# A change to a kernel

A Trainium2 kernel in raw Bass. Each change is traced through the code before it is run; then its result is given, and at the end why.

## The inputs

The reference program's inputs, by name, type and shape:

~~~text
L0_attn_x: float32 [4, 1024, 128]
L0_attn_W_in: float32 [128, 512]
L0_attn_conv_w: float32 [256, 4]
L0_attn_conv_b: float32 [256]
L0_attn_W_xproj: float32 [256, 40]
L0_attn_W_dt: float32 [8, 256]
L0_attn_b_dt: float32 [256]
L0_attn_A_log: float32 [256, 16]
L0_attn_D: float32 [256]
L0_attn_W_out: float32 [256, 128]
L0_ffn_wg: float32 [128, 8]
L0_ffn_w1: float32 [8, 128, 512]
L0_ffn_b1: float32 [8, 512]
L0_ffn_w2: float32 [8, 512, 128]
L0_ffn_b2: float32 [8, 128]
L1_attn_Wq: float32 [128, 128]
L1_attn_Wk: float32 [128, 128]
L1_attn_Wv: float32 [128, 128]
L1_attn_Wo: float32 [128, 128]
L1_attn_Wf1: float32 [128, 8]
L1_attn_Wf2: float32 [8, 128]
L1_attn_Wg1: float32 [128, 8]
L1_attn_Wg2: float32 [8, 128]
L1_attn_norm_weight: float32 [128]
L1_ffn_phi_w: float32 [2048, 128]
L1_ffn_phi_b: float32 [2048]
L1_ffn_expert_w: float32 [64, 128, 128]
L1_ffn_expert_b: float32 [64, 128]
~~~

## The kernel

This version passes the check below. Parts that the changes do not touch are left out, as marked.

~~~python
from contextlib import ExitStack
import numpy as np
import concourse.bass as bass
from concourse import mybir
F32 = mybir.dt.float32
BF16 = mybir.dt.bfloat16
U32 = mybir.dt.uint32
ALU = mybir.AluOpType
ACT = mybir.ActivationFunctionType
AX = mybir.AxisListType.X
P = 128
CHUNK = 512
EPS = 1e-5
LOWEST = -3.0e38
BATCH, TIME, D = 4, 1024, 128
TOKENS = BATCH * TIME
TILES = TOKENS // P
PER_BATCH = TIME // P
HALVES = TIME // CHUNK
CHUNKS = TOKENS // CHUNK
PER_CHUNK = CHUNK // P
E, K, H = 8, 2, 512
HB = H // P
CAP = K * (TOKENS // E)
SLOTS = E * CAP
ROW = D + 1
EC = CAP // CHUNK
FAR = float(1 << 20)
DI, DS, DCONV, RANK = 256, 16, 4, 8
DT = DI // P
CONV_PAD = DCONV - 1
LOW = 96 + RANK + 1
HEADS, HD = 16, 8
NEXP, PSLOT = 64, 32
SOFT = NEXP * PSLOT
ST = SOFT // P
EPT = P // PSLOT
NH = NEXP // 2
UNITS = 2 * TILES
RING = 4
HW = SOFT // 2
NA = 5
GROUP = 4
PUT = 8
ENGINES = 5
KEPT = (0, 2)
GROUPS = BATCH * DT
SCANS = GROUPS * DS
POOL_STATES, DVE_STATES = (1, 5, 7, 11, 15), (3, 9, 13)
TURNED_STATES, POOL_TERMS, DVE_TERMS = SCANS // 2, GROUPS * len(POOL_STATES), GROUPS * len(DVE_STATES)
NW = 6
YR = 4
SP = 4
NB = 4
ROUTES = ((0, 1), (1, 3), (3, 5), (5, 7), (7, 8))
R = len(ROUTES) + 1
CHOOSE, LOCATE = {2: 0, 4: 1, 6: 2}, {3: 0, 5: 1, 7: 2}
NKV = 8
ODD = 2
LEAD = 3
FIRST = 3
LAG = 3
WARM = 13
SLOT_BANKS = (1, 2, 3, 0)
LAST_TOKENS = ((TILES - 4, TILES - 2), (TILES - 2, TILES - 1), (TILES - 1, TILES))
BY_DVE, BY_POOL = (2, 6), (0, 1, 3, 4, 5, 7)
def build(nc, a, out, disp, ytok, bvals, vrows, lrows):
    with ExitStack() as ctx:
        def sb(name, shape, dt=F32):
            return ctx.enter_context(nc.sbuf_tensor(name, shape, dt))
        sems = {}
        def sem(name):
            if name not in sems:
                sems[name] = ctx.enter_context(nc.semaphore(name))
            return sems[name]
        def ds(start, size):
            return bass.ds(start, size)
        def repeat(eng, n, body):
            body(0, True)
            with eng.Fori(1, n) as i:
                body(i, False)
        X = sb("X", [P, TILES, D])
        XN = sb("XN", [P, TILES, ROW])
        XT = sb("XT", [P, BATCH, CONV_PAD + TIME])
        ps = ctx.enter_context(nc.psum_tensor("ps", [P, 8, CHUNK], F32))
        loads = [[], []]
        def resident(name, shape, src, dt=F32):
            t = sb("c_" + name, shape, dt)
            full = t[tuple(slice(None) for _ in shape)]
            loads[name not in ("ident", "rev", "wg", "row_id")].append((full, src))
            return t
        ident = resident("ident", [P, P], a["k_ident"])
        rev = resident("rev", [P, E], a["k_rev"])
        row_id = resident("row_id", [P, TILES], a["k_row_id"])
        wg = resident("wg", [P, E], a["L0_ffn_wg"])
        b1 = resident("b1", [P, E, HB], a["h_b1"])
        b2 = resident("b2", [P, E, D], a["L0_ffn_b2"].partition_broadcast(P))
        W_in = resident("W_in", [P, 2 * DI], a["L0_attn_W_in"])
        conv_w = resident("conv_w", [P, DT, DCONV], a["L0_attn_conv_w"].rearrange("(k p) n -> p k n", p=P))
        conv_b = resident("conv_b", [P, DT], a["h_conv_b"])
        W_x = resident("W_x", [P, DT, RANK + 2 * DS], a["L0_attn_W_xproj"].rearrange("(k p) n -> p k n", p=P))
        W_dt = resident("W_dt", [P, DI], a["h_W_dt"])
        A_log = resident("A_log", [P, DT, DS], a["L0_attn_A_log"].rearrange("(k p) n -> p k n", p=P))
        D_skip = resident("D_skip", [P, DT], a["h_D"])
        W_out = resident("W_out", [P, DT, D], a["L0_attn_W_out"].rearrange("(k p) n -> p k n", p=P))
        phiT = sb("c_phiT", [P, SOFT])
        center = resident("center", [P, P], a["k_center"])
        same_p = resident("same_p", [P, P], a["k_same_p"])
        Wq = resident("Wq", [P, D], a["L1_attn_Wq"])
        Wk = resident("Wk", [P, D], a["L1_attn_Wk"])
        Wv = resident("Wv", [P, D], a["L1_attn_Wv"])
        Wo = resident("Wo", [P, D], a["L1_attn_Wo"])
        Wfg1 = resident("Wfg1", [P, P], a["h_Wfg1"])
        Wfg2 = resident("Wfg2", [P, 2, D], a["h_Wfg2"])
        norm_w = resident("norm_w", [P, 1], a["h_norm_w"])
        head_mean = resident("head_mean", [P, P], a["k_head_mean"])
        tri = sb("tri", [P, P], BF16)
        row32 = sb("row32", [96, 32], BF16)
        onesb = sb("onesb", [P, P], BF16)
        mean_w = sb("mean_w", [P, P])
        segs = sb("segs", [P, 44 * E])
        eps = sb("eps", [P, 1])
        zero = sb("zero", [P, ROW])
        W_bc3 = sb("W_bc3", [P, DT, LOW])
        one_row = sb("one_row", [P, LOW], BF16)
        A_neg = sb("A_neg", [P, DT, DS])
        stats = sb("stats", [P, TILES, 6])
        ln_s = sb("ln_s", [P, 9, TILES])
        stage = sb("stage", [P, HALVES, CHUNK])
        ARENA = 120 * 256
        arena = sb("arena", [P, ARENA])
        class Cut:
            def __init__(self):
                self.at = 0
            def __call__(self, shape, dt=F32):
                n = int(np.prod(shape))
                words = n if dt != BF16 else (n + 1) // 2
                words = (words + 7) // 8 * 8
                assert self.at + words <= ARENA, (self.at + words, ARENA)
                t = arena[:, self.at:self.at + words]
                self.at += words
                if dt != F32:
                    t = t.bitcast(dt)
                t = t[:, 0:n]
                if len(shape) == 2:
                    t = t.rearrange("p (a b) -> p a b", b=shape[1])
                if len(shape) == 3:
                    t = t.rearrange("p (a b c) -> p a b c", b=shape[1], c=shape[2])
                return t
# ... lines 150 to 181 left out
        uc = cut([DT, BATCH, TIME])
# ... lines 183 to 326 left out
        def _(sp_):
# ... lines 328 to 330 left out
            def clear_wide(t, name):
                n = 8 * t.shape[1]
                sp_.dma_start(t.rearrange("(p a c) d -> p a (c d)", p=P, c=8),
                              blank[:, 0:n].unsqueeze(1).to_broadcast([P, SLOTS // P // 8, n])).then_inc(sem(name), 16)
            tokens_in(0)
            tokens_in(1)
            for dst, src in loads[0]:
                sp_.dma_start(dst, src).then_inc(sem("consts0"), 16)
            sp_.wait_ge(sem("prepared"), ZEROED)
            clear_wide(disp[0], "disp_zero")
            tokens_in(2)
            tokens_in(3)
            def clear(t, name):
                width = t.shape[1]
                sp_.dma_start(t.rearrange("(p a) d -> p a d", p=P),
                              zero[:, 0:width].unsqueeze(1).to_broadcast([P, SLOTS // P, width])).then_inc(sem(name), 16)
            for dst, src in loads[1]:
                sp_.dma_start(dst, src).then_inc(sem("consts1"), 16)
            def experts(m, k):
                dsp = disp[m].rearrange("(e c j p) d -> p (e c) j d", c=EC, j=PER_CHUNK, p=P)
                def weights(e, b):
                    sp_.dma_start(w1s[:, b, :], a["L0_ffn_w1"][ds(e, 1), :, :].rearrange("a d h -> (a d) h"))\
                        .then_inc(sem(f"w_in{b}"), 16)
                    sp_.dma_start(w2s[:, b, :, :], a["L0_ffn_w2"][ds(e, 1), :, :].rearrange("a (k p) d -> p (a k) d", p=P))\
                        .then_inc(sem(f"w_in{b}"), 16)
                weights(0, 0)
                weights(1, 1)
                if m == 0:
                    clear_wide(ytok[0], "ytok_zero")
                for g in range(TILES // PUT):
                    sp_.wait_ge(sem(f"put{g}"), 16 * K * PUT * (m + 1))
                if m == 1:
                    sp_.dma_start(XT[P - 1:P, :, CONV_PAD:], a["k_ones"]).then_inc(sem("x_one"), 16)
                def rows(chunk, c, turned):
                    if not below(turned, 1):
                        sp_.wait_ge(sem("d_T"), turned)
                        sp_.wait_ge(sem("y_at"), turned)
                    sp_.dma_start(dtile[:, c, :, :], dsp[:, ds(chunk, 1), :, :].rearrange("p a j d -> p (a j) d"))\
                        .then_inc(sem(f"d_in{c}"), 16)
                def pair(i, first, last=False):
                    for p in range(2):
                        if not (last and p == 1):
                            for c in range(EC):
                                rows(4 * i + 2 * p + 2 + c, c, 16 * m + 4 * i + 2 * p + c + 1)
                            if not (first and p == 0):
                                sp_.wait_ge(sem("l2"), done(m, 4 * i + 2 * p - 1))
                                weights(2 * i + p + 1, 1 - p)
                for c in range(EC):
                    rows(c, c, 0)
                pair(0, True)
                with sp_.Fori(1, E // 2 - 1) as i:
                    pair(i, False)
                pair(E // 2 - 1, False, True)
                for r in range(YR):
                    sp_.wait_ge(sem(f"y_put{r}"), 16 * PER_CHUNK * E // 2 * (m + 1))
                yv = ytok[m].rearrange("(p t q) d -> p t q d", p=P, q=K)
                for g in range(TILES // GROUP):
                    sp_.dma_start(yg[:, GROUP * g:GROUP * (g + 1), :, :], yv[:, GROUP * g:GROUP * (g + 1), :, :])\
                        .then_inc(sem(f"got{g}"), 16)
                if m == 1:
                    stage_end(sp_, k + 1)
            experts(0, 0)
            sp_.wait_ge(sem("gated"), CHUNKS)
            clear(disp[1], "disp_zero")
            clear(ytok[1], "ytok_zero")
            for v in range(CHUNKS):
                sp_.wait_ge(sem("dts"), 2 * (v + 1))
                sp_.dma_start(bvals[:, CHUNK * v:CHUNK * (v + 1)], BCf[:, CHUNK * v:CHUNK * (v + 1)]).then_inc(sem("stored"), 16)
            sp_.wait_ge(sem("stored"), 16 * CHUNKS)
            sp_.wait_ge(sem("x_ps"), CHUNKS)
            for g in range(SCANS):
                b, d, n = unit(g)
                if g >= NB:
                    sp_.wait_ge(sem("scan_in"), g + 1 - NB)
                sp_.dma_start(Bs[:, g % NB, :], bvals[n, TIME * b:TIME * (b + 1)].partition_broadcast(P)).then_inc(sem(f"row_in{g % NB}"), 16)
                if n in POOL_STATES:
                    i = nth(g, POOL_STATES)
                    if i >= 2:
                        sp_.wait_ge(sem("term_pool"), i - 1)
                    else:
                        sp_.wait_ge(sem("delta"), DT * (CHUNKS - 1 + i))
                    sp_.dma_start(Cs[:, i % 2, :], bvals[DS + n, TIME * b:TIME * (b + 1)].partition_broadcast(P)).then_inc(sem(f"Cs{i % 2}"), 16)
            sp_.wait_ge(sem("scan_sum"), SCANS)
            sp_.dma_start(phiT[:, :], a["h_phi_wT"]).then_inc(sem("consts1"), 16)
            stage_end(sp_, 2)
            sp_.wait_ge(sem("phi_ps"), 4)
            sp_.dma_start(phiT[P - 1:P, :], a["L1_ffn_phi_b"].rearrange("(a e) -> a e", a=1)).then_inc(sem("consts1"), 16)
            experts(1, 2)
            def soft(s):
                ebs = a["L1_ffn_expert_b"].rearrange("(s j) h -> j s h", j=EPT)
                def expert_weights(i):
                    if i < ST:
                        sp_.dma_start(We[:, EPT * i:EPT * (i + 1), :],
                                      a["L1_ffn_expert_w"][EPT * i:EPT * (i + 1), :, :].rearrange("n d h -> d n h")).then_inc(sem("we"), 16)
                    elif i < ST + EPT:
                        j = i - ST
                        sp_.dma_start(eb[PSLOT * j:PSLOT * (j + 1), :, :], ebs[j].partition_broadcast(PSLOT)).then_inc(sem("we"), 16)
                def load_rows(t):
                    q = t % len(Lt)
                    for u in (2 * t, 2 * t + 1):
                        sp_.wait_ge(sem(f"got{u % RING}"), stored_rows(s, u))
                    if t >= len(Lt):
                        sp_.wait_ge(sem("turned"), TURNED_STATES + 2 * (TILES * s + t - len(Lt) + 1))
                    elif q in (1, 2):
                        sp_.wait_ge(sem("xns"), TILES * s + TILES // 2 * q)
                    elif q == 3:
                        sp_.wait_ge(sem("Ed"), UNITS * (s + 1))
                        sp_.wait_ge(sem("Es"), UNITS * (s + 1))
                        sp_.wait_ge(sem("mD"), UNITS * (s + 1))
                        for r in range(RING):
                            sp_.wait_ge(sem(f"got{r}"), stored_rows(s, UNITS - 1))
                    sp_.dma_start(Lt[q], lrows[P * t:P * (t + 1), :]).then_inc(sem(f"row_in{q}"), 16)
                for u in range(UNITS):
                    sp_.wait_ge(sem("Lc"), UNITS * s + u + 1)
                    sp_.dma_start(lrows[P * (u // 2):P * (u // 2 + 1), HW * (u % 2):HW * (u % 2 + 1)], Lc[:, u % RING, :])\
                        .then_inc(sem(f"got{u % RING}"), 16)
                    if u % 3 == 2:
                        expert_weights(u // 3)
                    if u == UNITS // 2 + PER_BATCH:
                        load_rows(0)
                        load_rows(1)
                for t in range(2, TILES):
                    load_rows(t)
            soft(0)
            for b in range(BATCH):
                for h in range(HALVES):
                    half = slice(CHUNK * h, CHUNK * (h + 1))
                    sp_.wait_ge(sem("v_s"), 2 * b + h + 1)
                    sp_.dma_start(vrows[b][:, half], v_s[:, b % 2, half]).then_inc(sem(f"got{2 * b + h}"), 16)
                for h in range(HALVES):
                    sp_.wait_ge(sem(f"got{2 * b + h}"), value_rows_stored(2 * b + h))
                rows_by_v = vrows[b].rearrange("(h v) t -> v h t", v=HD)
                for v in range(HD):
                    n = HD * b + v
                    if n >= NB:
                        sp_.wait_ge(sem("scan_in"), SCANS + n + 1 - NB)
                    sp_.dma_start(vb[n % NB], rows_by_v[v].unsqueeze(1).to_broadcast([HEADS, HD, TIME]))\
                        .then_inc(sem(f"row_in{n % NB}"), 16)
                    if n == HD - 1:
                        sp_.wait_ge(sem("Y"), TILES)
                        sp_.dma_start(head_sum, a["k_head_sum"]).then_inc(sem("head_sum"), 16)
            sp_.wait_ge(sem("kq_ps"), 4 * BATCH)
            sp_.dma_start(XT[P - 1:P, :, CONV_PAD:], a["k_ones"]).then_inc(sem("x_one"), 16)
            sp_.wait_ge(sem("ln_XT"), 8 * 6)
            soft(1)
            rows_out = out.rearrange("b (j p) d -> p (b j) d", p=P)
            for c in range(CHUNKS - 1):
                sp_.wait_ge(sem("s_add"), CHUNKS + c + 1)
                sp_.dma_start(rows_out[:, 4 * c:4 * (c + 1), :], X[:, 4 * c:4 * (c + 1), :]).then_inc(sem("stored"), 16)
            for j, (t0, t1) in enumerate(LAST_TOKENS):
                sp_.wait_ge(sem("s_add"), 2 * CHUNKS + j)
                sp_.dma_start(rows_out[:, t0:t1, :], X[:, t0:t1, :]).then_inc(sem("stored"), 16)
            sp_.wait_ge(sem("stored"), 16 * (2 * CHUNKS - 1 + len(LAST_TOKENS)))
        @block.gpsimd
        def _(pool):
            pool.memset(onesb[:, :], 1.0).then_inc(sem("ones"), 1)
            pool.memset(mean_w[:, :], 1.0 / P).then_inc(sem("ones"), 1)
            pool.memset(segs[:, :], 1.0).then_inc(sem("ones"), 1)
            pool.wait_ge(sem("ones"), 3)
            for n in (PER_CHUNK, 2 * PER_CHUNK, TILES):
                pool.memset(segments(n).rearrange("p (e t) -> p e t", t=n)[:, :, 0:1], 0.0).then_inc(sem("ones"), 1)
            pool.memset(eps[:, :], EPS).then_inc(sem("ones"), 1)
            def experts(m, k):
                pool.wait_ge(sem("disp_zero"), 16 * (m + 1))
                for q, r, c0, c1 in [(0, r, *ROUTES[r]) for r in range(R - 1)] + [(1, R - 1, 0, CHUNKS)]:
                    hold(pool, sem("slots"), R * m + r + 1)
# ... lines 497 to 606 left out
            def query_term(n):
                if n % HD == 0:
                    pool.wait_ge(sem("kq"), 4 * (n // HD + 1))
                pool.wait_ge(sem("scan"), SCANS + n + 1)
                pool.tensor_tensor(kv[n % NKV], kv[n % NKV], q_s[:, n // HD % 2, :], ALU.mult).then_inc(sem("term_pool"), 1)
# ... lines 612 to 620 left out
            for n in range(HD * BATCH):
# ... lines 622 to 624 left out
                if v in BY_POOL:
                    query_term(n)
# ... lines 627 to 634 left out
        def _(act):
# ... lines 636 to 676 left out
            def first_taps(v, h):
                for d in range(DT):
                    hold(act, sem("u_sb"), DT * v + d + 1)
                    if not below(v, 1):
                        hold(act, sem("uc"), DT * (v - 1) + d + 1)
# ... lines 682 to 736 left out
            def project(b, first):
                for h in range(HALVES):
# ... lines 739 to 748 left out
                    for d in range(DT):
                        hold(act, sem(f"conv{d}"), v + 1)
                        act.activation(uc[:, d, ds(b, 1), CHUNK * h:CHUNK * (h + 1)].rearrange("p a t -> p (a t)"), cacc[:, d, :],
                                       ACT.Silu, bias=conv_b[:, d:d + 1]).then_inc(sem("uc"), 1)
# ... lines 753 to 778 left out
            def skip(q):
                b, d = q // DT, q % DT
                if q:
                    act.wait_ge(sem("yz"), q)
                act.activation(pbank(6, 2), uc[:, d, b, :], ACT.Copy, scale=D_skip[:, d:d + 1]).then_inc(sem("scan_fill"), 1)
# ... lines 784 to 806 left out
            for g in range(0, SCANS, 2):
# ... lines 808 to 812 left out
                if g >= DS and g % DS == 4 and g // DS + 1 < GROUPS:
# ... lines 814 to 1011 left out
            def query_bank(b):
                act.wait_ge(sem("kq"), 4 * (b + 1))
                if b:
                    act.wait_ge(sem("term_dve"), DVE_TERMS + len(BY_DVE) * b)
# ... lines 1016 to 1103 left out
        def _(dve):
# ... lines 1105 to 1324 left out
            dve.wait_ge(sem("uc"), DT * CHUNKS)
            dve.wait_ge(sem("delta"), DT * (CHUNKS - 2))
            def steps_times_u(q):
                b, d = q // DT, q % DT
                dve.tensor_tensor(dtu[:, q % 2, :], dlt[d][:, TIME * b:TIME * (b + 1)], uc[:, d, b, :], ALU.mult)\
                    .then_inc(sem("dtu"), 1)
            def spread_steps_times_u(q):
# ... lines 1332 to 1334 left out
                dve.tensor_tensor(dtu[:, q % 2, :], pbank(0, 2), uc[:, d, b, :], ALU.mult).then_inc(sem("dtu"), 1)
# ... lines 1336 to 1344 left out
            def gated(q):
                b, d = q // DT, q % DT
                dve.wait_ge(sem("scan_sum"), DS * (q + 1))
                dve.tensor_tensor(uc[:, d, b, :], pbank(6, 2), zs[:, d, b, :], ALU.mult).then_inc(sem("yz"), 1)
# ... lines 1349 to 1351 left out
            for g in range(0, SCANS, 2):
# ... lines 1353 to 1356 left out
                if q and g % DS == 6 and q + 1 < GROUPS:
# ... lines 1358 to 1371 left out
            gated(GROUPS - 1)
# ... lines 1373 to 1451 left out
                        ln_statistics(4, c, c % 2)
                def slot_scale(h):
                    dve.wait_ge(sem("slot_r"), 2 * s + h + 1)
                    dve.tensor_tensor(slotA[:, 1024 * h:1024 * (h + 1)], slotA[:, 1024 * h:1024 * (h + 1)],
                                      slotB[:, 1024 * h:1024 * (h + 1)], ALU.mult).then_inc(sem("slot_n"), 1)
                def fill_second(p):
                    dve.wait_ge(sem("mS"), CHUNKS * s + 1)
                    dve.wait_ge(sem("Ec"), 2 * first + p + 1)
                    dve.tensor_copy(pbank(2 * p, 2).rearrange("p (a b) -> p a b", b=P),
                                    mS[:, P:2 * P].unsqueeze(1).to_broadcast([P, ST // 2, P])).then_inc(sem("fill"), 1)
                slot_scale(0)
                fill_second(0)
                fill_second(1)
                slot_scale(1)
                tree(0)
                tree(1)
                weigh(0)
                for g in SLOT_BANKS:
                    dve.wait_ge(sem("Yt_ps"), 4 * s + SLOT_BANKS.index(g) + 1)
                    if g == SLOT_BANKS[0]:
                        dve.wait_ge(sem("we"), 16 * (ST + EPT) * (s + 1))
                        for r in range(RING):
                            dve.wait_ge(sem(f"got{r}"), stored_rows(s, UNITS - 1))
                    dve.tensor_tensor(Yt[:, 4 * g:4 * (g + 1), :], pbank(4 + g).rearrange("p (s h) -> p s h", h=D),
                                      eb[:, 4 * g:4 * (g + 1), :], ALU.add).then_inc(sem("Yt"), 1)
                tree(2)
                for t in range(FIRST, TILES):
                    weigh(t - 2)
                    c, step = (t - PER_CHUNK - LAG) // PER_CHUNK, (t - PER_CHUNK - LAG) % PER_CHUNK
                    if c >= 0 and step == 0:
                        add_and_measure(c)
                    if s == 0 and c >= 0 and step == 1:
                        ln_apply(4, c, c % 2)
                    tree(t)
                weigh(TILES - 2)
                if s == 0:
                    ln_apply(4, CHUNKS - 2, 0)
                weigh(TILES - 1)
                if s:
                    for t0, t1 in LAST_TOKENS:
                        residual(t0, t1)
                    return
                silu_kq(0, 0)
                scan(0)
                scan(1)
                add_and_measure(CHUNKS - 1)
                scan(2)
                ln_apply(4, CHUNKS - 1, 1)
                scan(3)
            def silu_kq(x, j):
                t, c = ((k_s, 1.0), (q_s, float(HD) ** -0.5))[j]
                for h in range(HALVES):
                    dve.wait_ge(sem("kq_sig"), 4 * x + 2 * j + h + 1)
                    dve.scalar_tensor_tensor(t[:, x % 2, CHUNK * h:CHUNK * (h + 1)], gla_bank(x, "kq"[j], h), c, sg[:, h, :], ALU.mult, ALU.mult)\
                        .then_inc(sem("kq"), 1)
            def scan(n):
                b, v = n // HD, n % HD
                if v == 0:
                    dve.wait_ge(sem("f_bank"), b + 1)
                dve.wait_ge(sem("scan_in"), SCANS + n + 1)
                dve.tensor_tensor_scan(kv[n % NKV], pbank(0, 2), kv[n % NKV], 0.0, ALU.mult, ALU.add)\
                    .then_inc(sem("scan"), 1)
            def query_term(n):
                dve.wait_ge(sem("scan"), SCANS + n + 1)
                dve.wait_ge(sem("q_bank"), n // HD + 1)
                dve.tensor_tensor(kv[n % NKV], kv[n % NKV], pbank(2, 2), ALU.mult).then_inc(sem("term_dve"), 1)
            def gated(y):
                dve.wait_ge(sem("scan_sum"), SCANS + HD * (y + 1))
                dve.tensor_tensor(og[:, y % 2, :], g_s[:, y % 2, :], pbank(4, 2), ALU.mult).then_inc(sem("og"), 1)
            def attended(c):
                dve.wait_ge(sem("a_out"), c + 1)
                xb = X[:, 4 * c:4 * (c + 1), :]
                dve.tensor_tensor(xb, xb, pbank(6 + c % 2).rearrange("p (j d) -> p j d", d=D), ALU.add).then_inc(sem("a_add"), 1)
                dve.wait_ge(sem("a_add"), c + 1)
                ln_statistics(5, c)
            soft(0, 3)
            silu_kq(0, 1)
            scan(4)
            scan(5)
            silu_kq(1, 0)
            query_term(2)
            scan(6)
            scan(7)
            silu_kq(1, 1)
            query_term(6)
            for b in range(1, BATCH):
                n = HD * b
                if b == 1:
                    scan(n)
                scan(n + 1)
                if b == BATCH - 1:
                    gated(b - 1)
                scan(n + 2)
                if b == 1:
                    scan(n + 3)
                if b < BATCH - 1:
                    gated(b - 1)
                    silu_kq(b + 1, 0)
                if b > 1:
                    scan(n + 3)
                query_term(n + 2)
                scan(n + 4)
                if b < BATCH - 1:
                    silu_kq(b + 1, 1)
                scan(n + 5)
                scan(n + 6)
                scan(n + 7)
                query_term(n + 6)
                if b < BATCH - 1:
                    scan(n + 8)
                attended(2 * b - 2)
                attended(2 * b - 1)
            ln_shift(5, 4)
            ln_shift(5, 5)
            gated(3)
            def place(c):
                dve.wait_ge(sem("ln_rstd"), 8 * 5 + c + 1)
                for t in range(PER_CHUNK * c, PER_CHUNK * (c + 1)):
                    ins = dve.tensor_scalar(XN[:, t, 0:D], X[:, t, :], ln_s[:, 4, t:t + 1], ln_s[:, 7, t:t + 1],
                                            ALU.subtract, ALU.mult)
                ins.then_inc(sem("ln_x"), 1)
            def last_batch():
                for h in range(HALVES):
                    attended(6 + h)
                for h in range(HALVES):
                    place(6 + h)
            soft(1, 5, last_batch)
        @block.tensor
        def _(pe):
            pe.wait_ge(sem("ones"), 7)
            pe.wait_ge(sem("consts0"), 16 * len(loads[0]))
            def warm(n, bank=7):
                for _ in range(n):
                    pe.matmul(pbank(bank)[:, 0:P], ident[:, :], ident[:, :], start=True, stop=True)
            def ln_turn(n, c, h, bank):
                v = 8 * n + c
                pe.wait_ge(sem("ln_x"), v + 1)
                if n in (1, 3):
                    pe.wait_ge(sem("ln_x_act"), CHUNKS * (n // 2) + c + 1)
                if not (isinstance(v, int) and v == 0):
                    pe.wait_ge(sem("ln_XT"), v)
                for j in range(PER_CHUNK):
                    row = normed(n, 4 * c + j) if n == 3 else stage[:, h, P * j:P * (j + 1)]
                    ins = pe.transpose(pbank(bank)[:, P * j:P * (j + 1)], row, ident[:, :])
                ins.then_inc(sem("ln_T"), 1)
            def gates(m, c):
                r = [c < c1 for c0, c1 in ROUTES].index(True)
                pe.wait_ge(sem("ln_XT"), 16 * m + c + 1)
                if r >= 2:
                    pe.wait_ge(sem("slots"), R * m + r - 1)
                for t in range(PER_CHUNK * c, PER_CHUNK * (c + 1)):
                    b, j = t // PER_BATCH, t % PER_BATCH
                    ins = pe.matmul(pbank((7, 4)[r % 2])[:, E * t:E * (t + 1)], XT[:, b, CONV_PAD + P * j:CONV_PAD + P * (j + 1)],
                                    wg[:, :], start=True, stop=True)
                if c + 1 == ROUTES[r][1]:
                    ins.then_inc(sem("logits"), 1)
            def count(m, r, q=0):
                c0, c1 = ROUTES[r] if q == 0 else (0, CHUNKS)
                at = slice(PER_CHUNK * c0 * E, PER_CHUNK * c1 * E)
                n = PER_CHUNK * (c1 - c0) * E
                pe.wait_ge(sem("masks"), R * m + r + 1)
                if r:
                    pe.wait_ge(sem("slots"), R * m + r)
                pe.matmul(pbank(5)[:, 0:n], tri[:, :], mask[:, q, at], start=True, stop=True)
                pe.matmul(pbank(5)[:, TILES * E:TILES * E + n], onesb[:, :], mask[:, q, at].rearrange("p (t e) -> p e t", e=E),
                          start=True, stop=True).then_inc(sem("counts"), 1)
            def stream(m, turn, ahead=None, start=0):
                for c in range(start, CHUNKS):
                    if ahead:
                        ahead(c)
                    if c == CHUNKS - 2:
                        warm(WARM, 6 if m else 0)
                    turn(c)
                    if c + 1 in CHOOSE:
                        count(m, CHOOSE[c + 1])
                    if c == CHUNKS - 1:
                        count(m, 3)
                    gates(m, c)
                count(m, 4)
                count(m, R - 1, 1)
            stream(0, lambda c: ln_turn(0, c, c % 2, 0))
            def xt(b, h, shift=0):
                return XT[:, ds(b, 1), CONV_PAD + CHUNK * h - shift:CONV_PAD + CHUNK * (h + 1) - shift].rearrange("p a t -> p (a t)")
            def project_u(v, b, h):
                for d in range(DT):
# ... lines 1637 to 1736 left out
            def low_rank(v, b, h):
                pe.wait_ge(sem("uc"), DT * (v + 1))
                if not below(v, 2):
                    pe.wait_ge(sem("bc_rest"), v - 1)
                for d in range(DT):
                    pe.matmul(pbank(6 + h)[0:LOW, :], W_bc3[:, d, :],
                              uc[:, d, ds(b, 1), CHUNK * h:CHUNK * (h + 1)].rearrange("p a t -> p (a t)"), start=(d == 0), stop=False)
# ... lines 1744 to 1766 left out
            def bank_free(g):
# ... lines 1768 to 1771 left out
                if g >= DS and g % DS == 6 and g // DS + 1 < GROUPS:
# ... lines 1773 to 1803 left out
            def project_out(c):
# ... lines 1805 to 1808 left out
                for j in range(PER_CHUNK):
                    t = PER_CHUNK * c + j
                    at = P * (t % PER_BATCH)
                    for d in range(DT):
                        ins = pe.matmul(projected(c)[:, P * j:P * (j + 1)], uc[:, d, t // PER_BATCH, at:at + P], W_out[:, d, :],
# ... lines 1814 to 1832 left out
            pe.wait_ge(sem("yz"), GROUPS)
# ... lines 1834 to 2055 left out
            def sum_heads(n):
                b, v = n // HD, n % HD
                if v in BY_DVE:
                    pe.wait_ge(sem("term_dve"), DVE_TERMS + len(BY_DVE) * b + BY_DVE.index(v) + 1)
                else:
                    pe.wait_ge(sem("term_pool"), POOL_TERMS + len(BY_POOL) * b + BY_POOL.index(v) + 1)
# ... lines 2062 to 2142 left out
def kernel(**inputs):
# ... lines 2144 to 2170 left out
    bvals = nc.dram_tensor("state_gates", (2 * DS, TOKENS), F32, kind="Internal").ap()
    vrows = nc.dram_tensor("value_rows", (BATCH, D, TIME), F32, kind="Internal").ap()
    lrows = nc.dram_tensor("logit_rows", (TOKENS, SOFT), F32, kind="Internal").ap()
    build(nc, a, out, disp, ytok, bvals, vrows, lrows)
    r = run_bass_kernel_spmd(nc, [named], core_ids=[0])
    return r.results[0]["out_x"]
~~~

## The check

Each version is built for the chip and then run in the instruction-level simulator with its race detector on. The run must end, and the outputs must be finite and agree with the reference within bounds. A version can fail by a data race, a semaphore race, a deadlock, NaN or inf, wrong values, a read of memory that it has not written, or a refusal by the build. The simulator fills memory that was never written with NaN and refuses most reads of bytes that still belong to an earlier tile.

## Change 1, to the kernel above

~~~diff
--- before.py
+++ after.py
@@ -411,6 +411,9 @@
                         sp_.wait_ge(sem("delta"), DT * (CHUNKS - 1 + i))
                     sp_.dma_start(Cs[:, i % 2, :], bvals[DS + n, TIME * b:TIME * (b + 1)].partition_broadcast(P)).then_inc(sem(f"Cs{i % 2}"), 16)
             sp_.wait_ge(sem("scan_sum"), SCANS)
+            sp_.wait_ge(sem("yz"), GROUPS)
+            sp_.dma_start(bvals.rearrange("a (b t) -> (a b) t", t=TIME), uc[:, 0, 3, :]).then_inc(sem("stored"), 16)
+            sp_.wait_ge(sem("stored"), 16 * CHUNKS + 16)
             sp_.dma_start(phiT[:, :], a["h_phi_wT"]).then_inc(sem("consts1"), 16)
             stage_end(sp_, 2)
             sp_.wait_ge(sem("phi_ps"), 4)
~~~

### Trace

1. The diff has one hunk, on the sync queue after `sp_.wait_ge(sem("scan_sum"), SCANS)`. It adds a wait for `yz` at GROUPS = 4 * 2 = 8. It then adds a DMA from `uc[:, 0, 3, :]` in SBUF to all of DRAM `bvals`, adding 16 to `stored`. Last it adds a wait for `stored` at 16 * 8 + 16 = 144. It touches no PSUM bank.

2. Shapes and legality. `bvals` is (2 * 16, 4096) = (32, 4096) F32. The view `"a (b t) -> (a b) t"` with t = 1024 gives 32 * 4 = 128 rows of 1024. Row strides merge, since 4 * 1024 = 4096. `uc = cut([DT, BATCH, TIME])` defaults to F32, so the source is 128 partitions by 1024 F32. Dtypes match, so there is no cast on the sync queue. The partition comes from dim 0 and the inner run is contiguous. The operand is legal.

3. Can the `yz` wait hang? `gated(q)` on the vector engine increments `yz` once per q, after `dve.wait_ge(sem("scan_sum"), DS * (q + 1))`. The last call is `gated(GROUPS - 1)`, which needs `scan_sum` at 128 and gives yz = 8. The tensor engine already waits for `yz` at GROUPS. Neither the printed `gated` nor its wait needs the phiT load that now stands behind the new lines on sync. The wait is reachable.

4. Is the source written and settled? `uc[:, 0, 3, :]` is d = 0, b = 3, hence q = 6. Its last printed write is in `gated(6)`, the seventh increment of `yz`. Waiting for 8 covers it. The tensor engine's `project_out` only reads `uc`, and read against read is harmless. The bytes are arena space and a later stage may reuse them. The DMA is complete at `stored` 144, before `stage_end(sp_, 2)`. The body of `stage_end` is left out, but the sync engine's arrival now comes after completion.

5. Does the write into `bvals` meet a pending read? The sync queue loads `Bs` for g = 0, 1, ..., 64, ..., 127 and `Cs` for pool states. For g = 127 the row is `bvals[15, 3072:4096]`, signalled on `row_in3`. The scans and terms consume these rows before the summed result reaches `scan_sum` 128. The products of the other states also feed the sums counted by `scan_sum`. No printed line reads `bvals` afterwards, so the overwritten values reach no printed consumer.

6. Is the local `stored` wait exact? Eight stores of gate chunks give 8 * 16 = 128, and `sp_.wait_ge(sem("stored"), 16 * CHUNKS)` passed before the scans. Only the new DMA is then in flight on this semaphore. At 144 it alone can meet the wait, so this one is sound.

7. What do later waits on `stored` expect? The final phase issues c = 0..6, seven stores of four tiles each, then three more through `LAST_TOKENS`, all on `stored`. Then comes `sp_.wait_ge(sem("stored"), 16 * (2 * CHUNKS - 1 + len(LAST_TOKENS)))` = 16 * 18 = 288. Before the change the total was 128 + 112 + 48 = 288, so the wait needed every increment. Now the base is 144 and the total is 144 + 160 = 304. The threshold was not raised.

8. Following the end by hand: after c = 0 the full count is 160, after c = 3 it is 208, after c = 6 it is 256. The three token stores bring 272, 288 and 304. The wait for 288 needs only 144 of the 160 outstanding. Could queue order still fix which ones? The Trainium skill's DMA page says completion is not FIFO per issuing engine, and that two DMAs in flight sharing one semaphore can fill each other's count. So nine of ten stores, or partial engine counts from all ten, can meet it. No wait between the stores separates them by completion: each waits for `s_add` from the vector engine, not for `stored`. The last output rows may be unlanded when sync leaves its block.

9. Could another printed line close that gap? Nothing follows the final wait on sync, and no other printed line waits for `stored`. The block's end is not described in a way that stands in for a DMA's full count.

10. Weighing: the copy itself is ordered, legal and writes a dead buffer. The surplus 16 on `stored` makes the final wait ambiguous among ten stores in flight. In the simulator the output values may still come out right. The forecast is a semaphore race at the last wait for 288.

Verdict before the run: it fails with a semaphore race (chance of passing: 22 in 100).

### Result

The version failed with a semaphore race.

~~~text
SemaphoreRace: SP (I-18017) waits for semaphore $134 stored >= 288, which can be met by SP (I-1338) (incremented it to 160), SP (I-1340) (incremented it to 176), SP (I-1342) (incremented it to 192), SP (I-1344) (incremented it to 208), SP (I-1346) (incremented it to 224), SP (I-1348) (incremented it to 240), SP (I-1350) (incremented it to 256), SP (I-1352) (incremented it to 272), SP (I-1354) (incremented it to 288) and also by SP (I-1340) (incremented it to 176), SP (I-1342) (incremented it to 192), SP (I-1344) (incremented it to 208), SP (I-1346) (incremented it to 224), SP (I-1348) (incremented it to 240), SP (I-1350) (incremented it to 256), SP (I-1352) (incremented it to 272), SP (I-1354) (incremented it to 288), SP (I-1356) (incremented it to 304): on hardware the wait may pass after either.
~~~

## Trying a fix

Step 7 found it: the added copy of `uc[:, 0, 3, :]` brings `stored` to 144, so the ten output stores end at 304 while the last wait still asks 288. The message's 160 to 304 are those stores; any nine meet 288. The threshold must count the copy's 16. The other waits on `stored` printed, 128 and 144, are exact.

~~~diff
--- before.py
+++ after.py
@@ -484,5 +484,5 @@
                 sp_.wait_ge(sem("s_add"), 2 * CHUNKS + j)
                 sp_.dma_start(rows_out[:, t0:t1, :], X[:, t0:t1, :]).then_inc(sem("stored"), 16)
-            sp_.wait_ge(sem("stored"), 16 * (2 * CHUNKS - 1 + len(LAST_TOKENS)))
+            sp_.wait_ge(sem("stored"), 16 * (2 * CHUNKS + len(LAST_TOKENS)))
         @block.gpsimd
         def _(pool):
~~~

The last wait becomes 16 * (16 + 3) = 304, which is 128 + 16 + 112 + 48, so it needs every increment and cannot pass early or hang. The patch adds no instruction and no space. What is left is a second fault: a data race of the copy with a left-out read of `bvals` or a left-out write of `uc`. The waits for `scan_sum` and `yz` make that unlikely. Chance of passing: 90 in 100.

The patched version passed the check.

The run confirms that 304 takes every increment, and reports no race on the kept copy; it was not run on a chip. The patch cures the fault: the last wait now needs all ten stores, with no added order and nothing given up. The second fault that the forecast left open, a guess about left-out lines, did not show.

## Why change 1 failed

The rule that decides the case is the message's: a wait may not be met by different sets of unordered DMA increments in flight. The ground is the DMA page of the Trainium skill: DMAs in flight on one semaphore can fill each other's count. Before the change the full total equalled the threshold, so the same unordered stores were safe.

On a chip (not run) the failing version's wait could pass with an output store unlanded. Whether anything reads `out` before it lands is not settled by the printed code.

The trace in hindsight. The forecast was right, by the true cause, and steps 7 and 8 decided it. A statement of step 9 is false. Step 9 says "no other printed line waits for `stored`"; two earlier sync waits do, at 128 and at 144. Both precede the ten stores, so neither closes the gap. Step 5 leaned partly on left-out lines for the products of the other states, and step 8 took `s_add` as coming from the vector engine although its increments are not printed. The patched version keeps the copy and passed, which agrees with steps 2 to 6 on its legality and order.

To carry over. When an added DMA increments a semaphore that later waits use with absolute thresholds, recount every later wait on it. A threshold below the full total, with several DMAs in flight, can be met without one that it should count, unless each increment left over is ordered after the wait or after the increments that it counts.
